# A change to a kernel

A Trainium2 kernel in raw Bass. Each change is traced through the code before it is run; then its result is given, and at the end why.

## The inputs

The reference program's inputs, by name, type and shape:

~~~text
x: float32 [16, 64, 256]
ctx_1024: float32 [16, 1601, 256]
L0_xattn_Wq: float32 [256, 256]
L0_xattn_bq: float32 [256]
L0_xattn_Wk: float32 [256, 256]
L0_xattn_bk: float32 [256]
L0_xattn_Wv: float32 [256, 256]
L0_xattn_bv: float32 [256]
L0_xattn_Wo: float32 [256, 256]
L0_xattn_bo: float32 [256]
L0_attn_weight_q: float32 [256, 256]
L0_attn_weight_k: float32 [256, 256]
L0_attn_weight_v: float32 [256, 256]
L0_attn_theta: float32 [256]
L0_ffn_in_proj_w: float32 [768, 256]
L0_ffn_in_proj_b: float32 [768]
L0_ffn_out_proj_w: float32 [256, 256]
L0_ffn_out_proj_b: float32 [256]
L0_ffn_ln1_g: float32 [256]
L0_ffn_ln1_b: float32 [256]
L0_ffn_ln2_g: float32 [256]
L0_ffn_ln2_b: float32 [256]
L0_ffn_wg: float32 [256, 8]
L0_ffn_w1: float32 [8, 256, 1024]
L0_ffn_b1: float32 [8, 1024]
L0_ffn_w2: float32 [8, 1024, 256]
L0_ffn_b2: float32 [8, 256]
L1_xattn_norm_w: float32 [256]
L1_xattn_norm_b: float32 [256]
L1_xattn_norm1_w: float32 [256]
L1_xattn_norm1_b: float32 [256]
L1_xattn_Wq: float32 [256, 256]
L1_xattn_bq: float32 [256]
L1_xattn_Wk: float32 [256, 256]
L1_xattn_bk: float32 [256]
L1_xattn_Wv: float32 [256, 256]
L1_xattn_bv: float32 [256]
L1_xattn_Wo: float32 [256, 256]
L1_xattn_bo: float32 [256]
L1_attn_input_weights: float32 [256, 256]
L1_attn_xis: float32 [256]
L1_attn_proj_matrix: float32 [256, 256]
L1_ffn_q_node_w: float32 [15, 256]
L1_ffn_q_node_b: float32 [15]
L1_ffn_q_w1: float32 [16, 256, 64]
L1_ffn_q_b1: float32 [16, 64]
L1_ffn_q_w2: float32 [16, 64, 256]
L1_ffn_q_b2: float32 [16, 256]
L1_ffn_k_node_w: float32 [15, 256]
L1_ffn_k_node_b: float32 [15]
L1_ffn_k_w1: float32 [16, 256, 64]
L1_ffn_k_b1: float32 [16, 64]
L1_ffn_k_w2: float32 [16, 64, 256]
L1_ffn_k_b2: float32 [16, 256]
L1_ffn_v_node_w: float32 [15, 256]
L1_ffn_v_node_b: float32 [15]
L1_ffn_v_w1: float32 [16, 256, 64]
L1_ffn_v_b1: float32 [16, 64]
L1_ffn_v_w2: float32 [16, 64, 256]
L1_ffn_v_b2: float32 [16, 256]
~~~

## The kernel

This version passes the check below. Parts that the changes do not touch are left out, as marked.

~~~python
from contextlib import ExitStack
import concourse.bass as bass
import math
import numpy as np
from concourse import mybir
F32 = mybir.dt.float32
BF16 = mybir.dt.bfloat16
F32R = mybir.dt.float32r
ALU = mybir.AluOpType
ACT = mybir.ActivationFunctionType
X = mybir.AxisListType.X
XY = mybir.AxisListType.XY
B, L, D = 16, 64, 256
S = 1601
P = 128
N = B * L
NT = N // P
KD = D // P
NC = -(-S // P)
# ... lines 20 to 25 left out
EPS = 1e-5
H0, HD0 = 4, 64
E, CAP, FF = 8, N // 8, 1024
# ... lines 29 to 31 left out
RESIDENT = 4
H1, HD1 = 16, 16
NLEAF, NNODE, DEPTH, TREES = 16, 15, 4, 3
HALF = N // 2
# ... lines 36 to 54 left out
class Signals:
# ... lines 56 to 61 left out
    def close(self):
        self.nc.clear_and_free_semaphores(list(self.made.values()))
        self.nc.all_engine_barrier()
class Core:
    def __init__(self, nc, ctx):
        self.nc, self.sig = nc, None
        self.psum = ctx.enter_context(nc.psum_tensor("psum", [P, 8, 512], F32))
        self.params, self.packs = {}, {}
    def tensor(self, ctx, name, shape, dt=F32):
        return ctx.enter_context(self.nc.sbuf_tensor(name, shape, dt))
    def phase(self, build, *args):
        self.sig = Signals(self.nc)
# ... lines 74 to 83 left out
    def p(self, name):
        return self.params[name]
# ... lines 86 to 89 left out
def norm_vector(dve, sig, tag, scratch, src, dst, ready=(), gain=None, shift=None):
    stats, moments, var, std, rstd = scratch
    for s, v in ready:
        dve.wait_ge(s, v)
    for t in range(NT):
        dve.bn_stats(stats[:, t, :], src[:, t, :]).then_inc(sig(f"{tag}_stats"), 1)
    for t in range(NT):
        dve.wait_ge(sig(f"{tag}_stats"), t + 1)
        dve.bn_aggr(moments[:, t, :], stats[:, t, :]).then_inc(sig(f"{tag}_moments"), 1)
    dve.wait_ge(sig(f"{tag}_moments"), NT)
    dve.tensor_scalar(var[:, :], moments[:, :, 1], EPS, None, ALU.add).then_inc(sig(f"{tag}_var"), 1)
    dve.wait_ge(sig(f"{tag}_std"), 1)
    dve.reciprocal(rstd[:, :], std[:, :]).then_inc(sig(f"{tag}_rstd"), 1)
    dve.wait_ge(sig(f"{tag}_rstd"), 1)
    for t in range(NT):
        dve.tensor_scalar(dst[:, t, :], src[:, t, :], moments[:, t, 0:1], rstd[:, t:t + 1],
                          ALU.subtract, ALU.mult).then_inc(sig(f"{tag}_out"), 1)
    if gain is not None:
        dve.wait_ge(sig(f"{tag}_out"), NT)
        for t in range(NT):
            dve.tensor_tensor(dst[:, t, :], dst[:, t, :], gain, ALU.mult).then_inc(sig(f"{tag}_gained"), 1)
# ... lines 111 to 116 stand in the diff
def turn_tensor(pe, core, tag, src, first, ready, free=()):
    for s, v in free:
# ... lines 119 to 131 left out
def turn_scalar(act, core, tag, dst, first, group=False, affine=None):
# ... lines 133 to 142 left out
def turn_vector(dve, core, tag, dst, first, group=False, affine=None):
# ... lines 144 to 153 left out
def project_tensor(pe, core, tag, weight, src, first, src_tag, free=(), ready=()):
# ... lines 155 to 164 left out
def project_scalar(act, core, tag, dst, first, bias=None, scale=1.0):
    for c in range(2):
        act.wait_ge(core.sig(f"{tag}_ps"), 2 * c + 1)
        b = 0.0 if bias is None else bias[:, 0:1]
        act.activation(dst[:, 0, c * HALF:(c + 1) * HALF], core.psum[:, first + 2 * c, :],
                       ACT.Identity, bias=b, scale=scale).then_inc(core.sig(f"{tag}_a"), 1)
def project_vector(dve, core, tag, dst, first, bias, op=ALU.add):
    for c in range(2):
        dve.wait_ge(core.sig(f"{tag}_ps"), 2 * c + 2)
        dve.tensor_scalar(dst[:, 1, c * HALF:(c + 1) * HALF], core.psum[:, first + 2 * c + 1, :],
                          bias[:, 1:2], None, op).then_inc(core.sig(f"{tag}_d"), 1)
def both(sig, tag, v=2):
    return [(sig(f"{tag}_a"), v), (sig(f"{tag}_d"), v)]
def rows_tensor(pe, core, tag, src, weight, first, waits):
# ... lines 179 to 193 left out
def phase_topk_read(core, x, drams, cR, cstats):
    nc, sig, ps = core.nc, core.sig, core.psum
    with ExitStack() as ctx:
# ... lines 197 to 199 left out
        stats, moments, var, std, rstd = scratch_of(core, ctx, "a_ln")
# ... lines 201 to 212 left out
        negmax = core.tensor(ctx, "a_negmax", [P, 2])
        fence = core.tensor(ctx, "a_fence", [P, 1])
        total = core.tensor(ctx, "a_total", [P, NT])
        inv = core.tensor(ctx, "a_inv", [P, NT])
# ... lines 217 to 221 left out
        row, shift = spare[:, 2 * KD * D:2 * KD * D + D], spare[:, 2 * KD * D + D:2 * KD * D + 2 * D]
        block = ctx.enter_context(nc.Block())
# ... lines 224 to 227 left out
        SETS = [(FIRST,), (FIRST - 1,), (3, 4, 5), (0, 1, 2)]
# ... lines 229 to 242 left out
        def _(pool):
            pool.memset(probs[:, :, S:], 0.0).then_inc(sig("a_padded"), 1)
            pool.wait_ge(sig("a_pa1_in"), 16)
            pool.tensor_copy(bvs[:, :, :], core.p("l0_bv").unsqueeze(2).broadcast_to([P, KD, P])).then_inc(sig("a_bvs"), 1)
            def subtract(n):
                pool.wait_ge(sig("a_exp"), n + 1)
                pool.wait_ge(sig("a_gone"), n + 1)
                pool.tensor_tensor(probs[:, n % 2, 0:S], probs[:, n % 2, 0:S], left[:, n % 2, :], ALU.subtract)\
                    .then_inc(sig("a_probs"), 1)
            def add_out(n):
                pool.wait_ge(sig("a_out"), n + 1)
                pool.tensor_tensor(x[:, TILE[n], :], x[:, TILE[n], :], read[:, TILE[n], :], ALU.add).then_inc(sig("a_x"), 1)
            for n in range(3):
                subtract(n)
            pool.wait_ge(sig("a_row"), 1)
            pool.tensor_tensor(shift, row, core.p("l0_bo"), ALU.add).then_inc(sig("a_shift"), 1)
            pool.wait_ge(sig("a_ln_out"), NT)
            pool.wait_ge(sig("a_shift"), 1)
            pool.tensor_tensor(x[:, :, :], x[:, :, :], shift.unsqueeze(1).broadcast_to([P, NT, D]), ALU.add)\
                .then_inc(sig("a_biased"), 1)
            pool.wait_ge(sig("a_biased"), 1)
            for n in range(3, LAST):
                subtract(n)
                add_out(n - 3)
            for n in range(LAST - 3, LAST):
                add_out(n)
        @block.sync
        def _(sp):
# ... lines 271 to 298 left out
        def _(pe):
# ... lines 300 to 312 left out
            def bias(g):
# ... lines 314 to 336 left out
            def turn_probs(n, g):
                u = n % 2
                if g == 0:
                    if n < LAST:
                        pe.wait_ge(sig("a_probs"), n + 1)
                    else:
                        pe.wait_ge(sig("a_last_probs"), 1)
                if n or g >= 2:
                    pe.wait_ge(sig("a_probsT"), 4 * n + g - 1)
                elif g == 0:
                    taken(pe, "keyqT", len(SETS) - 1)
                    pe.wait_ge(sig("a_padded"), 1)
                for c in range(4 * g, min(4 * g + 4, NC)):
                    last = pe.transpose(ps[0:ROWS, T_BANK + g % 2, (c % 4) * P:(c % 4 + 1) * P],
                                        probs[:, u, c:NC * ROWS:NC], core.p("ident"))
                last.then_inc(sig("a_probsT_ps"), 1)
# ... lines 353 to 457 left out
        def _(act):
            def take(g, k, bank, dst, tag, bias=None):
                act.wait_ge(sig(f"{tag}_ps"), 2 * g + k + 1)
                act.activation(dst[:, k, cols_of(g)], ps[:, bank + k, 0:len(SETS[g]) * P], ACT.Identity,
                               bias=0.0 if bias is None else bias[:, k:k + 1]).then_inc(sig(f"{tag}_a"), 1)
# ... lines 463 to 483 left out
            def exp_left(n):
# ... lines 485 to 489 left out
                act.activation(picked[:, :], best[:, u, :, :].rearrange("p r e -> p (r e)"), ACT.Exp,
                               bias=negmax[:, u:u + 1], accum_out=total[:, n:n + 1]).then_inc(sig("a_total"), 1)
# ... lines 492 to 572 left out
        def _(dve):
# ... lines 574 to 588 left out
            def take(g, bank, dst, tag, bias=None):
                dve.wait_ge(sig(f"{tag}_ps"), 2 * g + 2)
                out, src = dst[:, 1, cols_of(g)], ps[:, bank + 1, 0:len(SETS[g]) * P]
# ... lines 592 to 599 left out
            def choose(n):
# ... lines 601 to 605 left out
                for r in range(ROUNDS):
                    src = scores[:, u, :] if r == 0 else left[:, u, :]
# ... lines 608 to 641 left out
def row_stats(dve, cR, cstats, first, chunks=range(2 * NC)):
    for i in chunks:
        b, c = first + i // NC, i % NC
        last = dve.bn_stats(cstats[:, b * NC + c, :], cR[:, (NT - 1 - b // 2) % 2, b % 2, c, :])
    return last
def phase_retention(core, x, drams, cR, cstats):
    nc, sig, ps = core.nc, core.sig, core.psum
    with ExitStack() as ctx:
        scratch = scratch_of(core, ctx, "b_ln")
# ... lines 651 to 657 left out
        rstd = core.tensor(ctx, "b_rstd", [P, RESIDENT, NC])
        sT = core.tensor(ctx, "b_sT", [P, NT, P])
        rowvar = rstd[:, :, :].rearrange("p b c -> p (b c)")
        block = ctx.enter_context(nc.Block())
        @block.sync
        def _(sp):
            sp.wait_ge(sig("b_rstd"), 1)
            sp.dma_start(drams["row_stds"][0:RESIDENT].rearrange("b (p c) -> p b c", c=NC), rstd[:, :, :])\
              .then_inc(sig("b_stds_out"), 16)
            sp.wait_ge(sig("b_stds_out"), 16)
        @block.tensor
        def _(pe):
            turn_tensor(pe, core, "b_xnT", xn, 0, [(sig("b_ln_out"), True)])
            project_tensor(pe, core, "b_qT", core.w("ret_wq"), xnT, 4, "b_xnT")
            project_tensor(pe, core, "b_kT", core.w("ret_wk"), xnT, 0, "b_xnT", free=both(sig, "b_xnT"))
            rows_tensor(pe, core, "b_v", xnT, core.w("ret_wv"), 4, both(sig, "b_qT"))
            for s, n in both(sig, "b_kT"):
                pe.wait_ge(s, n)
            for t in range(NT):
                for k in range(KD):
                    last = pe.matmul(ps[:, t // 4, (t % 4) * P:(t % 4 + 1) * P], kT[:, k, t * P:(t + 1) * P],
                                     qT[:, k, t * P:(t + 1) * P], start=(k == 0), stop=(k == KD - 1))
                if t % 4 == 3:
                    last.then_inc(sig("b_sT_ps"), 1)
            pe.wait_ge(sig("b_v"), NT // 2)
            for t in range(NT):
                pe.wait_ge(sig("b_sT"), t // 4 + 1)
                last = pe.matmul(ps[:, 4 + t // 2, (t % 2) * D:(t % 2 + 1) * D], sT[:, t, :], v[:, t, :],
                                 start=True, stop=True)
                if t % 2:
                    last.then_inc(sig("b_out_ps"), 1)
        @block.scalar
        def _(act):
            act.activation(theta[:, :], core.p("ret_theta"), ACT.Exp, scale=0.0).then_inc(sig("b_theta"), 1)
            norm_scalar(act, sig, "b_ln", scratch)
            turn_scalar(act, core, "b_xnT", xnT, 0)
            act.wait_ge(sig("b_theta"), 1)
            project_scalar(act, core, "b_qT", qT, 4, scale=theta[:, 0:1])
            project_scalar(act, core, "b_kT", kT, 0, scale=theta[:, 0:1])
            for i in range(NT // 2):
                act.wait_ge(sig("b_v_ps"), i + 1)
                act.activation(v[:, 2 * i:2 * i + 2, :], two(ps[:, 4 + i, :]), ACT.Copy).then_inc(sig("b_v"), 1)
            act.wait_ge(sig("b_rowvar"), 1)
            act.activation(diff[:, :], rowvar, ACT.Sqrt).then_inc(sig("b_rowstd"), 1)
        @block.vector
        def _(dve):
# ... lines 704 to 707 left out
            for i, (tag, dst, bank) in enumerate((("b_qT", qT, 5), ("b_qT", qT, 7), ("b_kT", kT, 1), ("b_kT", kT, 3))):
                c = i % 2
                dve.wait_ge(sig(f"{tag}_ps"), 2 * c + 2)
                dve.tensor_scalar(dst[:, 1, c * HALF:(c + 1) * HALF], ps[:, bank, :], theta[:, 1:2], None, ALU.mult)                   .then_inc(sig(f"{tag}_d"), 1)
# ... lines 712 to 728 left out
            for i in range(2):
                dve.wait_ge(sig("b_sT_ps"), i + 1)
                dve.tensor_tensor(sT[:, 4 * i:4 * i + 4, :], ps[:, i, :].rearrange("p (t n) -> p t n", t=4), decay,
                                  ALU.mult).then_inc(sig("b_sT"), 1)
# ... lines 733 to 737 left out
            dve.reciprocal(rowvar, diff[:, :]).then_inc(sig("b_rstd"), 1)
def phase_moe(core, x, drams):
    with ExitStack() as ctx:
        w1 = core.tensor(ctx, "moe_w1", [P, RING, KD, FF])
        w2 = core.tensor(ctx, "moe_w2", [P, RING, FC, D])
        y1 = core.tensor(ctx, "moe_in", [P, NT, D])
# ... lines 744 to 751 left out
def phase_mha(core, x, y1, w1, w2, drams):
    nc, sig, ps = core.nc, core.sig, core.psum
    G, J = 8, 8
    with ExitStack() as ctx:
        params = core.load_pack(ctx, "pb1")
        scratch = scratch_of(core, ctx, "m_ln")
        scratch2 = scratch_of(core, ctx, "m_ln2")
        xf = core.tensor(ctx, "m_xf", [P, NT, D])
        xfT = core.tensor(ctx, "m_xfT", [P, KD, N])
        qT = core.tensor(ctx, "m_qT", [P, KD, N])
        kT = core.tensor(ctx, "m_kT", [P, KD, N])
# ... lines 763 to 769 stand in the diff
        negmax = core.tensor(ctx, "m_negmax", [P, 2, H0])
        total = core.tensor(ctx, "m_total", [P, 2, H0])
        inv = core.tensor(ctx, "m_inv", [P, 2, H0])
        block = ctx.enter_context(nc.Block())
        def group(T, g):
            return T[:, :, :].rearrange("p k (l n) -> p k l n", l=B)[:, :, :, J * g:J * g + J]
        @block.sync
        def _(sp):
            sp.dma_start(params[:, :], drams["pb1"]).then_inc(sig("m_params_in"), 16)
# ... lines 779 to 784 stand in the diff
            turn_tensor(pe, core, "m_xfT", xf, 0, [(sig("m_ln_out"), True)])
            project_tensor(pe, core, "m_qT", core.w("mha_wqT"), xfT, 4, "m_xfT", ready=both(sig, "m_xfT"))
# ... lines 787 to 798 stand in the diff
                for h in range(H0):
                    r = 64 * (h % 2)
                    last = pe.matmul(ps[:, 2 * (g % 2) + h % 2, (h // 2) * P:(h // 2 + 1) * P], qT[r:r + 64, h // 2, g * P:(g + 1) * P],
# ... lines 802 to 814 stand in the diff
                    pe.wait_ge(sig("m_oT_d"), g - 1)
                for q in range(H0):
                    h, r = 2 * (q % 2) + q // 2, 64 * (q // 2)
                    last = pe.matmul(ps[r:r + 64, 6 + g % 2, (h // 2) * P:(h // 2 + 1) * P],
                                     vG[:, g, h * HD0:(h + 1) * HD0], probT[:, g % 2, q, :],
                                     start=True, stop=True, tile_position=(0, r))
                last.then_inc(sig("m_oT_ps"), 1)
            for sm, n in both(sig, "m_kT"):
# ... lines 823 to 830 stand in the diff
            rows_tensor(pe, core, "m_proj", oT, core.w("mha_woT"), 0, both(sig, "m_oT", G) + [(sig("m_probT"), G)])
        @block.scalar
        def _(act):
            norm_scalar(act, sig, "m_ln", scratch)
            turn_scalar(act, core, "m_xfT", xfT, 0, group=True)
            act.wait_ge(sig("m_params_in"), 16)
# ... lines 837 to 844 stand in the diff
                    exps(g + 1)
                act.wait_ge(sig("m_probT_ps"), g + 1)
                act.activation(probT[:, g % 2, :, :], ps[:, 4 + g % 2, :], ACT.Copy).then_inc(sig("m_probT"), 1)
                act.wait_ge(sig("m_oT_ps"), g + 1)
                act.activation(group(oT, g)[:, 0, :, :], ps[:, 6 + g % 2, 0:P].rearrange("p (l j) -> p l j", j=J),
                               ACT.Copy).then_inc(sig("m_oT_a"), 1)
            norm_scalar(act, sig, "m_ln2", scratch2)
        @block.vector
        def _(dve):
            norm_vector(dve, sig, "m_ln", scratch, x, xf)
            turn_vector(dve, core, "m_xfT", xfT, 0, group=True)
            dve.wait_ge(sig("m_params_in"), 16)
            project_vector(dve, core, "m_qT", qT, 4, core.p("mha_bq"))
            project_vector(dve, core, "m_kT", kT, 0, core.p("mha_bk"))
            bv = core.p("mha_bv").unsqueeze(1).broadcast_to([P, 2, D])
            for i in range(G // 2):
                dve.wait_ge(sig("m_vG_ps"), i + 1)
                dve.tensor_tensor(vG[:, 2 * i:2 * i + 2, :], two(ps[:, 4 + i, :]), bv, ALU.add).then_inc(sig("m_vG"), 1)
            mask = core.p("mha_mask").unsqueeze(1).broadcast_to([P, 2, 2 * P])
# ... lines 864 to 914 stand in the diff
        scratch = scratch_of(core, ctx, "c_ln")
        y1T = core.tensor(ctx, "c_y1T", [P, KD, N])
        logit = core.tensor(ctx, "c_logit", [P, NT, E])
        tmp = core.tensor(ctx, "c_tmp", [P, NT, E])
        pref = core.tensor(ctx, "c_pref", [P, NT, E])
        oneh = core.tensor(ctx, "c_oneh", [P, NT, E])
# ... lines 921 to 925 left out
        gate, slot = col[:, 0, :], col[:, 1, :]
        place = core.tensor(ctx, "c_place", [P, NT, E * CAP], F32R)
        placeT = core.tensor(ctx, "c_placeT", [P, E, N], F32R)
# ... lines 929 to 934 stand in the diff
        def experts(eng, hidden, output):
            hidden(0, 0, first=True)
# ... lines 937 to 939 left out
            with eng.Fori(1, E // RING) as i:
# ... lines 941 to 948 left out
        def _(sp):
            with sp.Fori(1, E // RING) as i:
                for u in range(RING):
                    sp.wait_ge(sig("c_y_ps"), RING * (i - 1) + u + 1)
                    load_expert(sp, sig, w1, w2, drams, bass.ds(RING * i + u, 1), u)
        @block.gpsimd
        def _(pool):
            for t in range(NT):
# ... lines 957 to 962 stand in the diff
            pe.wait_ge(sig("c_params_in"), 16)
            for c in range(2):
                for s, n in both(sig, "c_y1T", c + 1):
# ... lines 966 to 978 left out
            for t in range(NT):
                pe.wait_ge(sig("c_y1L"), t + 1)
                pe.wait_ge(sig("c_place"), t + 1)
                for k in range(KD):
                    for c in range(2):
                        for h in range(2):
                            last = pe.matmul(ps[:, 2 * k + c, :], part[h][:, t, k * P:(k + 1) * P],
# ... lines 986 to 1001 stand in the diff
                pe.wait_ge(sig(f"c_w1_in{u}"), 16 * i + 16)
                for q in range(2):
# ... lines 1004 to 1010 left out
            def output(i, u, first=False):
# ... lines 1012 to 1017 left out
                    last = pe.matmul(ps[:, 2 + u % 2, 0:D], hT[:, u % 2, f, :], w2[:, u, f, :], start=(f == 0),
                                     stop=(f == FC - 1))
# ... lines 1020 to 1026 stand in the diff
                        last = pe.matmul(ps[:, 4 + t // 2, (t % 2) * D:(t % 2 + 1) * D],
                                         placeT[:, e, t * P:(t + 1) * P], part[h][:, e, :],
                                         start=(e == 0 and h == 0), stop=(e == E - 1 and h == 1))
                if t % 2:
                    last.then_inc(sig("c_back_ps"), 1)
        @block.scalar
        def _(act):
            for t in range(NT):
                act.activation(part[0][:, t, :], y1[:, t, :], ACT.Copy).then_inc(sig("c_y1H"), 1)
            turn_scalar(act, core, "c_y1T", y1T, 0)
            act.wait_ge(sig("c_params_in"), 16)
            for dst, name in ((triB, "moe_tri"), (onesB, "moe_ones")):
# ... lines 1039 to 1048 stand in the diff
            turn_vector(dve, core, "c_y1T", y1T, 0)
            wide = lambda a: a.unsqueeze(2).broadcast_to([P, NT, E])
            row = lambda name: core.p(name).unsqueeze(1).broadcast_to([P, NT, E])
            small = [0]
            def step(ins):
                small[0] += 1
# ... lines 1055 to 1060 stand in the diff
            step(dve.tensor_tensor(pref[:, :, :], logit[:, :, :], wide(col[:, 2, :]), ALU.is_equal))
            step(dve.tensor_tensor(pref[:, :, :], pref[:, :, :], row("moe_prefer"), ALU.mult))
            step(dve.tensor_reduce(col[:, 3, :], pref[:, :, :], X, ALU.max))
            dve.tensor_tensor(onehB[:, :, :], pref[:, :, :], wide(col[:, 3, :]), ALU.is_equal)\
               .then_inc(sig("c_onehB"), 1)
            dve.tensor_tensor(oneh[:, :, :], pref[:, :, :], wide(col[:, 3, :]), ALU.is_equal).then_inc(sig("c_oneh"), 1)
            dve.tensor_tensor(tmp[:, :, :], logit[:, :, :], wide(col[:, 2, :]), ALU.subtract).then_inc(sig("c_less"), 1)
# ... lines 1068 to 1071 left out
            step(dve.tensor_tensor(tmp[:, :, :], oneh[:, :, :], row("moe_base"), ALU.mult))
            step(dve.tensor_reduce(col[:, 5, :], tmp[:, :, :], X, ALU.add))
            dve.wait_ge(sig("c_count_ps"), 1)
            step(dve.tensor_tensor(tmp[:, :, :], ps[:, 5, 0:NT * E].rearrange("p (t e) -> p t e", t=NT),
                                   oneh[:, :, :], ALU.mult))
            step(dve.tensor_reduce(col[:, 6, :], tmp[:, :, :], X, ALU.add))
            step(dve.tensor_scalar(col[:, 7, :], col[:, 6, :], float(CAP), float(4 * E * CAP), ALU.is_gt, ALU.mult))
            step(dve.scalar_tensor_tensor(col[:, 3, :], col[:, 6, :], -1.0, col[:, 5, :], ALU.add, ALU.add))
            dve.tensor_tensor(slot, col[:, 3, :], col[:, 7, :], ALU.add).then_inc(sig("c_slot"), 1)
            dve.wait_ge(sig("c_slot"), 1)
# ... lines 1082 to 1091 stand in the diff
                n = RING * i + u
                if not (first and u < 2):
                    dve.wait_ge(sig("c_y_ps"), n - 1)
                for q in range(2):
                    dve.wait_ge(sig("c_hT_ps"), 2 * n + q + 1)
# ... lines 1097 to 1102 stand in the diff
                at = bass.ds(n, 1)
                if not (first and u < 2):
# ... lines 1105 to 1111 left out
                dve.tensor_tensor(low, y[:, u % 2, :], high.bitcast(F32), ALU.subtract).then_inc(sig("c_yL"), 1)
            experts(dve, hidden, output)
            for t in range(NT):
# ... lines 1115 to 1124 stand in the diff
    CHUNKS = [(0, 4), (4, 7), (7, 10), (10, NC)]
    SPANS = [(P * a, min(P * z, SE) - P * a) for a, z in CHUNKS]
# ... lines 1127 to 1130 left out
    UPPER = [("k", 1, 0), ("k", 1, 1), ("k", 1, 2), ("k", 1, 3), ("v", 4, 0), ("v", 5, 0), ("v", 6, 0)]
    ORDER = LOWER + UPPER
# ... lines 1133 to 1146 stand in the diff
    LAST_P, LAST_D = len(POOL_ADDS), len(VECTOR_ADDS)
    TILES = [(0,), (4, 5, 6, 7), (1, 2, 3)]
    FIRST_TOPS = {9: (0, 1), 10: (2, 3), 11: (4, 5, 6, 7), 12: (8, 9, 10, 11), 13: (12, 13), 14: (14, 15)}
    S_BANK, M_BANK, V_BANK, F_BANK = 0, 2, 4, 6
    PRODUCTS = [(0, 0), (0, 1), (1, 0)]
# ... lines 1152 to 1157 left out
    with ExitStack() as ctx:
# ... lines 1159 to 1168 left out
        row_stats, row_moments = (core.tensor(ctx, f"d_row_{name}", [P, NC, n]) for name, n in (("stats", 6), ("moments", 2)))
        row_std, eps = core.tensor(ctx, "d_row_std", [P, NC]), core.tensor(ctx, "d_eps", [P, 1])
        scratch, scratch3 = (scratch_of(core, ctx, f"d_ln{i}") for i in (0, 2))
        gain, spread, std2 = (core.tensor(ctx, f"d_{name}", [P, NT]) for name in ("gain", "spread", "std2"))
# ... lines 1173 to 1191 left out
        negmax = core.tensor(ctx, "d_negmax", [P, 4])
# ... lines 1193 to 1206 left out
        block = ctx.enter_context(nc.Block())
# ... lines 1208 to 1220 left out
        def _(sp):
# ... lines 1222 to 1337 left out
        def low_rows(eng, b, q, done="d_rowlows"):
            s0, w = SPANS[q]
            wait(eng, "d_rows", 4 * b + q + 1)
            eng.tensor_tensor(rowsT[:, 1, :, s0:s0 + w], raw[:, :, s0:s0 + w],
                              rowsT[:, 0, :, s0:s0 + w].bitcast(F32), ALU.subtract).then_inc(sig(done), 1)
# ... lines 1343 to 1348 left out
        def _(pool):
            pool.memset(eps[:, :], EPS).then_inc(sig("d_eps"), 1)
# ... lines 1351 to 1353 left out
            pool.tensor_scalar(half[:, :, :], core.p("parity").unsqueeze(2).broadcast_to([P, 2, L]), HD1 ** -0.5, None,
                               ALU.mult).then_inc(sig("d_masks"), 1)
            pool.wait_ge(sig("d_masks"), 1)
            pool.tensor_copy(mask[:, :, :], core.p("parity").unsqueeze(2).broadcast_to([P, 2, L])).then_inc(sig("d_masks"), 1)
            pool.wait_ge(sig("d_masks"), 2)
            def own_queries(b, m):
# ... lines 1360 to 1367 left out
                pool.tensor_tensor(own[:, m, :, :], QT[:, m, cols].unsqueeze(1).broadcast_to([P, 2, L]), half[:, :, :],
                                   ALU.mult).then_inc(sig("d_own_whole"), 1)
            def own_lows(b, m):
                n = 2 * b + m
                wait(pool, "d_ownH", n + 1)
                pool.tensor_tensor(ownHL[:, m, 1, :], own[:, m, :, :].rearrange("p h q -> p (h q)"),
                                   ownHL[:, m, 0, :].bitcast(F32), ALU.subtract).then_inc(sig("d_own"), 1)
# ... lines 1375 to 1440 left out
        def _(pe):
# ... lines 1442 to 1449 left out
            for w, col in (("l1_wk", 0), ("l1_wv", 2)):
                for m in range(KD):
                    for k in range(KD):
# ... lines 1453 to 1459 stand in the diff
                if ORDER[before[1]][0] == "k":
                    wait(pe, "d_lows", KEYS * before[0] + key_number(before[1]))
                else:
                    wait(pe, "d_fill", FILLS * before[0] + before[1] + 1)
                if kind == "k":
# ... lines 1465 to 1467 left out
                    steps = [(k, a, c) for k in range(KD) for a, c in PRODUCTS]
                    for k, a, c in steps:
                        last = pe.matmul(ps[:, bank, 0:w], wk[:, a, k, j * P:(j + 1) * P], rowsT[:, c, k, s0:s0 + w],
                                         start=((k, a, c) == steps[0]), stop=((k, a, c) == steps[-1]))
                else:
                    for c in range(2 * j, min(2 * j + 2, NC)):
# ... lines 1474 to 1484 stand in the diff
                if v == 0:
                    wait(pe, f"d_queries_in{m}", 48 * (b + 1))
                    wait(pe, "d_shift", n)
                if v % 4 == 0:
                    wait(pe, f"d_stack_in{m}{j}", 48 * (b + 1))
                wait(pe, "d_top", TOPS * n + v - 1)
                pe.matmul(ps[:, M_BANK + v % 2, 0:w], queries[0:96, m, j, :], stack[0:96, m, j, s0:s0 + w],
                          start=True, stop=True).then_inc(sig("d_top_ps"), 1)
            def shift(b, m):
                n = 2 * b + m
                wait(pe, "d_negmax", n + 1)
                pe.matmul(ps[MARKS, M_BANK, 0:P], negmax[:, :], core.p("ident"), start=True, stop=True,
                          tile_position=(0, 96)).then_inc(sig("d_negmax_ps"), 1)
# ... lines 1498 to 1534 left out
            def batch(i, u, rows=True, fills=True):
                b = 2 * i + u
                first = b == 0
                for m in range(2):
                    nxt = (b, 1) if m == 0 else (b + 1, 0)
                    ahead = fills or m == 0
                    for g, chunks in enumerate(GROUPS):
# ... lines 1542 to 1553 stand in the diff
                        if g:
                            for c in GROUPS[g - 1]:
                                weigh(b, u, m, c)
                        elif m or not first:
# ... lines 1558 to 1564 stand in the diff
                for k in range(KD):
                    for i, t in enumerate(tiles):
                        last = pe.transpose(ps[:, first + k, i * P:(i + 1) * P], nat[:, t, k * P:(k + 1) * P],
                                            core.p("ident"))
# ... lines 1569 to 1619 left out
        def _(act):
            def rows_of(b, q):
# ... lines 1622 to 1627 left out
                act.activation(rowsT[:, 0, :, s0:s0 + w], raw[:, :, s0:s0 + w], ACT.Copy).then_inc(sig("d_rows"), 1)
            def take_fill(b, u, n):
# ... lines 1630 to 1636 left out
                else:
                    c = 2 * j
                    if c + 1 < NC:
                        act.activation(val[:, u, c:c + 2, :], two(ps[:, bank, :]), ACT.Copy).then_inc(sig("d_fill"), 1)
                    else:
                        act.activation(val[0:SL, u, c, :], ps[0:SL, bank, 0:D], ACT.Copy).then_inc(sig("d_fill"), 1)
# ... lines 1643 to 1670 left out
            def row_stds(done):
                act.wait_ge(sig("d_row_moments"), 2 * done + 2)
                wait(act, "d_row_std_out", 16 * done)
                act.activation(row_std[:, :], row_moments[:, :, 1], ACT.Ln, bias=eps[:, 0:1]).then_inc(sig("d_row_ln"), 1)
                act.wait_ge(sig("d_row_ln"), done + 1)
                act.activation(row_std[:, :], row_std[:, :], ACT.Exp, scale=-0.5).then_inc(sig("d_row_std"), 1)
# ... lines 1677 to 1685 left out
            def turn(tiles, first, tag, v):
                act.wait_ge(sig(f"{tag}_ps"), 2 * v - 1)
                cols = slice(tiles[0] * P, (tiles[-1] + 1) * P)
                act.activation(natT[:, 0, cols], ps[:, first, 0:len(tiles) * P], ACT.Identity,
                               bias=core.p("n_bcol")[:, 0:1], scale=core.p("n_wcol")[:, 0:1]).then_inc(sig(f"{tag}_a"), 1)
            def project(tiles, first, tag, v):
                act.wait_ge(sig(f"{tag}_ps"), 2 * v - 1)
                cols = slice(tiles[0] * P, (tiles[-1] + 1) * P)
                act.activation(QT[:, 0, cols], ps[:, first, 0:len(tiles) * P], ACT.Identity,
                               bias=core.p("l1_bq")[:, 0:1]).then_inc(sig(f"{tag}_a"), 1)
# ... lines 1696 to 1744 left out
        def _(dve):
            stats, moments, var, std, rstd = scratch
# ... lines 1747 to 1850 left out
            def batch(i, u, rows=True, fills=True):
                b = 2 * i + u
                first = b == 0
                for m in range(2):
                    nxt = (b, 1) if m == 0 else (b + 1, 0)
# ... lines 1856 to 1927 left out
def phase_tail(core, x, drams, out):
    nc, sig, ps = core.nc, core.sig, core.psum
    HC = 8
    with ExitStack() as ctx:
        core.load_pack(ctx, "pe")
        core.load_pack(ctx, "pf")
        scratch = scratch_of(core, ctx, "e_ln")
        stats, moments, var, std, rstd = scratch_of(core, ctx, "f_ln")
# ... lines 1936 to 1961 left out
        s, s1 = (raw[:, 1, (2 + i) * N:(3 + i) * N].rearrange("p (i t n) -> p i t n", i=2, t=4) for i in range(2))
        prob = raw[:, 0, 0:N].rearrange("p (i t n) -> p i t n", i=2, t=4)
        probT = raw[:, 0, N:2 * N].rearrange("p (t n) -> p t n", t=NT)
        negmax = core.tensor(ctx, "f_negmax", [P, NT])
        total = core.tensor(ctx, "f_total", [P, NT])
        inv = core.tensor(ctx, "f_inv", [P, NT])
        b1 = core.p("ff_b1").rearrange("p (j c) -> p j c", j=TREES)
        b2 = [core.tensor(ctx, f"f_b2{c}", [LEAVES, 3 * D], F32R) for c in "HL"]
        PRODUCTS = [(0, 0), (0, 1), (1, 0)]
# ... lines 1971 to 1992 left out
        block = ctx.enter_context(nc.Block())
# ... lines 1994 to 2175 left out
            def turn_probs(i):
                pe.wait_ge(sig("f_prob"), i + 1)
                if i == 0:
                    pe.wait_ge(sig("f_val"), 2)
                for q in range(4):
                    last = pe.transpose(ps[:, 4 + i, q * P:(q + 1) * P], prob[:, i, q, :], core.p("ident"))
                last.then_inc(sig("f_probT_ps"), 1)
# ... lines 2183 to 2389 left out
        core = Core(nc, ctx)
# ... lines 2391 to 2474 left out
    ctx = a["ctx_1024"]
# ... lines 2476 to 2498 left out
~~~

## The check

Each version is built for the chip and then run in the instruction-level simulator with its race detector on. The run must end, and the outputs must be finite and agree with the reference within bounds. A version can fail by a data race, a semaphore race, a deadlock, NaN or inf, wrong values, a read of memory that it has not written, or a refusal by the build. The simulator fills memory that was never written with NaN and refuses most reads of bytes that still belong to an earlier tile. The race detector takes semaphore waits and drains, with what follows from them, as order. Queue order serves between TensorE's matmuls and transposes, except in the row-tile case below; on another engine it does not order a compute instruction's write after an earlier compute instruction's read, whatever the distance. It also counts as data races, when nothing orders them, two engines on one PSUM bank and 32-partition quadrant, reads included; two matmuls from different row tiles of one tiling mode into one bank and quadrant; and two Pool instructions in which different Q7 cores both read or both write the same 16 partitions, the cores being counted from each operand's start partition. A wait on an engine's compute instruction covers its earlier compute instructions. Most reads of SBUF or PSUM bytes last written under another tensor's name are refused, padding included.

## Change 1, to the kernel above

~~~diff
--- before.py
+++ after.py
@@ -111,6 +111,27 @@
         for t in range(NT):
             dve.wait_ge(sig(f"{tag}_gained"), t + 1)
             dve.tensor_tensor(dst[:, t, :], dst[:, t, :], shift, ALU.add).then_inc(sig(f"{tag}_shifted"), 1)
+def moments_of(dve, sig, tag, scratch, src, tiles):
+    stats, moments = scratch[0], scratch[1]
+    for t in tiles:
+        dve.bn_stats(stats[:, t, :], src[:, t, :]).then_inc(sig(f"{tag}_stats"), 1)
+    for t in tiles:
+        dve.wait_ge(sig(f"{tag}_stats"), t + 1)
+        dve.bn_aggr(moments[:, t, :], stats[:, t, :]).then_inc(sig(f"{tag}_moments"), 1)
+def gained_norm(dve, sig, tag, scratch, src, dst, gain, shift):
+    _, moments, var, std, rstd = scratch
+    dve.wait_ge(sig(f"{tag}_moments"), NT)
+    dve.tensor_scalar(var[:, :], moments[:, :, 1], EPS, None, ALU.add).then_inc(sig(f"{tag}_var"), 1)
+    for t in range(NT):
+        dve.scalar_tensor_tensor(src[:, t, :], src[:, t, :], moments[:, t, 0:1], gain, ALU.subtract, ALU.mult)\
+           .then_inc(sig(f"{tag}_gained"), 1)
+    dve.wait_ge(sig(f"{tag}_std"), 1)
+    dve.reciprocal(rstd[:, :], std[:, :]).then_inc(sig(f"{tag}_rstd"), 1)
+    dve.wait_ge(sig(f"{tag}_rstd"), 1)
+    for t in range(NT):
+        dve.wait_ge(sig(f"{tag}_gained"), t + 1)
+        dve.scalar_tensor_tensor(dst[:, t, :], src[:, t, :], rstd[:, t:t + 1], shift(t), ALU.mult, ALU.add)\
+           .then_inc(sig(f"{tag}_shifted"), 1)
 def norm_scalar(act, sig, tag, scratch):
     act.wait_ge(sig(f"{tag}_var"), 1)
     act.activation(scratch[3][:, :], scratch[2][:, :], ACT.Sqrt).then_inc(sig(f"{tag}_std"), 1)
@@ -763,7 +784,6 @@
         vG = core.tensor(ctx, "m_vG", [P, G, D])
         oT = core.tensor(ctx, "m_oT", [P, KD, N])
         s = core.tensor(ctx, "m_s", [P, 2, H0, P])
-        s1 = core.tensor(ctx, "m_s1", [P, 2, H0, P])
         prob = core.tensor(ctx, "m_prob", [P, 2, H0, P])
         probn = core.tensor(ctx, "m_probn", [P, 2, H0, P])
         probT = core.tensor(ctx, "m_probT", [P, 2, H0, P])
@@ -779,6 +799,21 @@
             sp.dma_start(core.packs["pc"][:, :], drams["pc"]).then_inc(sig("c_params_in"), 16)
             for u in range(RING):
                 load_expert(sp, sig, w1, w2, drams, bass.ds(u, 1), u)
+        @block.gpsimd
+        def _(pool):
+            pool.wait_ge(sig("m_params_in"), 16)
+            pool.wait_ge(sig("m_xfT_ps"), 2 * KD)
+            pool.tensor_tensor(xf[:, :, :], xf[:, :, :], core.p("mha_bo").unsqueeze(1).broadcast_to([P, NT, D]), ALU.add)\
+                .then_inc(sig("m_biased"), 1)
+            for g in range(G):
+                u = g % 2
+                pool.wait_ge(sig("m_inv"), g + 1)
+                pool.wait_ge(sig("m_prob"), H0 * (g + 1))
+                if g >= 2:
+                    pool.wait_ge(sig("m_probT_ps"), g - 1)
+                pool.tensor_tensor(probn[:, u, :, :], prob[:, u, :, :],
+                                   inv[:, u, :].unsqueeze(2).broadcast_to([P, H0, P]), ALU.mult)\
+                    .then_inc(sig("m_probn"), 1)
         @block.tensor
         def _(pe):
             pe.wait_ge(sig("m_params_in"), 16)
@@ -787,12 +822,14 @@
             project_tensor(pe, core, "m_kT", core.w("mha_wkT"), xfT, 0, "m_xfT", free=both(sig, "m_xfT"))
             for sm, n in both(sig, "m_qT"):
                 pe.wait_ge(sm, n)
-            for g in range(G):
+            def group_values(g):
                 for k in range(KD):
                     last = pe.matmul(ps[:, 4 + g // 2, (g % 2) * D:(g % 2 + 1) * D], xfT[:, k, g * P:(g + 1) * P],
                                      core.w("mha_wvT")[:, k, :], start=(k == 0), stop=(k == KD - 1))
                 if g % 2:
                     last.then_inc(sig("m_vG_ps"), 1)
+            for g in range(2):
+                group_values(g)
             def scores(g):
                 if g >= 2:
                     pe.wait_ge(sig("m_s"), g - 1)
@@ -802,13 +839,14 @@
                                      kT[r:r + 64, h // 2, g * P:(g + 1) * P], start=True, stop=True,
                                      tile_position=(r, 0))
                 last.then_inc(sig("m_s_ps"), 1)
-            def values(g):
+            def turn_probs(g):
                 pe.wait_ge(sig("m_probn"), g + 1)
                 if g >= 2:
                     pe.wait_ge(sig("m_probT"), g - 1)
                 for h in range(H0):
                     last = pe.transpose(ps[:, 4 + g % 2, h * P:(h + 1) * P], probn[:, g % 2, h, :], core.p("ident"))
                 last.then_inc(sig("m_probT_ps"), 1)
+            def values(g):
                 pe.wait_ge(sig("m_probT"), g + 1)
                 if g >= 2:
                     pe.wait_ge(sig("m_oT_a"), g - 1)
@@ -823,8 +861,11 @@
                 pe.wait_ge(sm, n)
             scores(0)
             scores(1)
+            for g in range(2, G):
+                group_values(g)
             pe.wait_ge(sig("m_vG"), G // 2)
             for g in range(G):
+                turn_probs(g)
                 if g + 2 < G:
                     scores(g + 2)
                 values(g)
@@ -837,8 +878,14 @@
             project_scalar(act, core, "m_qT", qT, 4, core.p("mha_bq"))
             project_scalar(act, core, "m_kT", kT, 0, core.p("mha_bk"))
             def exps(g):
-                act.wait_ge(sig("m_s1"), g + 1)
-                act.activation(prob[:, g % 2, :, :], s1[:, g % 2, :, :], ACT.Exp).then_inc(sig("m_prob"), 1)
+                u = g % 2
+                act.wait_ge(sig("m_negmax"), g + 1)
+                if g >= 2:
+                    act.wait_ge(sig("m_probn"), g - 1)
+                    act.wait_ge(sig("m_inv"), g - 1)
+                for h in range(H0):
+                    act.activation(prob[:, u, h, :], s[:, u, h, :], ACT.Exp, bias=negmax[:, u, h:h + 1],
+                                   accum_out=total[:, u, h:h + 1]).then_inc(sig("m_prob"), 1)
             exps(0)
             for g in range(G):
                 if g + 1 < G:
@@ -864,51 +911,43 @@
             def masked(g):
                 u = g % 2
                 dve.wait_ge(sig("m_s_ps"), g + 1)
+                if g >= 2:
+                    dve.wait_ge(sig("m_prob"), H0 * (g - 1))
                 dve.scalar_tensor_tensor(s[:, u, :, :].rearrange("p (r m) n -> p r (m n)", r=2),
                                          ps[:, 2 * u:2 * u + 2, 0:2 * P],
                                          HD0 ** -0.5, mask, ALU.mult, ALU.add).then_inc(sig("m_s"), 1)
                 dve.wait_ge(sig("m_s"), g + 1)
                 dve.tensor_reduce(negmax[:, u, :], s[:, u, :, :], X, ALU.max, negate=True)\
                    .then_inc(sig("m_negmax"), 1)
-                dve.wait_ge(sig("m_negmax"), g + 1)
+            def inverse(g):
+                u = g % 2
+                dve.wait_ge(sig("m_prob"), H0 * (g + 1))
                 if g >= 2:
-                    dve.wait_ge(sig("m_prob"), g - 1)
-                dve.tensor_tensor(s1[:, u, :, :], s[:, u, :, :],
-                                  negmax[:, u, :].unsqueeze(2).broadcast_to([P, H0, P]), ALU.add)\
-                   .then_inc(sig("m_s1"), 1)
-            def normed(g):
-                u = g % 2
-                dve.wait_ge(sig("m_prob"), g + 1)
-                dve.tensor_reduce(total[:, u, :], prob[:, u, :, :], X, ALU.add).then_inc(sig("m_total"), 1)
-                dve.wait_ge(sig("m_total"), g + 1)
+                    dve.wait_ge(sig("m_probn"), g - 1)
                 dve.reciprocal(inv[:, u, :], total[:, u, :]).then_inc(sig("m_inv"), 1)
-                dve.wait_ge(sig("m_inv"), g + 1)
-                if g >= 2:
-                    dve.wait_ge(sig("m_probT_ps"), g - 1)
-                dve.tensor_tensor(probn[:, u, :, :], prob[:, u, :, :],
-                                  inv[:, u, :].unsqueeze(2).broadcast_to([P, H0, P]), ALU.mult)\
-                   .then_inc(sig("m_probn"), 1)
             def out(g):
                 dve.wait_ge(sig("m_oT_ps"), g + 1)
                 dve.wait_ge(sig("m_oT_a"), g + 1)
                 dve.tensor_copy(group(oT, g)[:, 1, :, :], ps[:, 6 + g % 2, P:2 * P].rearrange("p (l j) -> p l j", j=J))\
                    .then_inc(sig("m_oT_d"), 1)
-            masked(0)
+            for g in range(2):
+                masked(g)
             for g in range(G):
-                if g + 1 < G:
-                    masked(g + 1)
-                normed(g)
-                if g:
-                    out(g - 1)
+                if g >= 2:
+                    out(g - 2)
+                inverse(g)
+                if g + 2 < G:
+                    masked(g + 2)
+            out(G - 2)
             out(G - 1)
+            dve.wait_ge(sig("m_biased"), 1)
             for i in range(NT // 2):
                 dve.wait_ge(sig("m_proj_ps"), i + 1)
                 dve.tensor_tensor(y1[:, 2 * i:2 * i + 2, :], two(ps[:, i, :]), xf[:, 2 * i:2 * i + 2, :], ALU.add)\
                    .then_inc(sig("m_res"), 1)
-            for t in range(NT):
-                dve.wait_ge(sig("m_res"), t // 2 + 1)
-                dve.tensor_tensor(y1[:, t, :], y1[:, t, :], core.p("mha_bo"), ALU.add).then_inc(sig("m_y"), 1)
-            norm_vector(dve, sig, "m_ln2", scratch2, y1, y1, [(sig("m_y"), NT)], core.p("ln1_g"), core.p("ln1_b"))
+                dve.wait_ge(sig("m_res"), i + 1)
+                moments_of(dve, sig, "m_ln2", scratch2, y1, range(2 * i, 2 * i + 2))
+            gained_norm(dve, sig, "m_ln2", scratch2, y1, y1, core.p("ln1_g"), lambda t: core.p("ln1_b"))
 def phase_experts(core, x, y1, w1, w2, drams):
     nc, sig, ps = core.nc, core.sig, core.psum
     with ExitStack() as ctx:
@@ -929,6 +968,9 @@
         part = [core.tensor(ctx, f"c_part{c}", [P, NT, D], F32R) for c in "HL"]
         disp = core.tensor(ctx, "c_disp", [P, KD, E * CAP])
         hT = core.tensor(ctx, "c_hT", [P, 2, FC, CAP])
+        spread = core.tensor(ctx, "c_spread", [P, NT, P])
+        number = core.tensor(ctx, "c_number", [P, 1])
+        numbers = core.tensor(ctx, "c_numbers", [P, E])
         y = y1T[:, 0, 0:2 * D].rearrange("p (u d) -> p u d", u=2)
         y2 = y1T[:, :, :].rearrange("p k n -> p (k n)").rearrange("p (t d) -> p t d", t=NT)
         block = ctx.enter_context(nc.Block())
@@ -957,6 +999,9 @@
                 pool.wait_ge(sig("c_y1H"), t + 1)
                 pool.tensor_tensor(part[1][:, t, :], y1[:, t, :], part[0][:, t, :].bitcast(F32), ALU.subtract)\
                     .then_inc(sig("c_y1L"), 1)
+            pool.wait_ge(sig("c_params_in"), 16)
+            pool.tensor_tensor(x[:, :, :], x[:, :, :], core.p("ln2_b").unsqueeze(1).broadcast_to([P, NT, D]), ALU.add)\
+                .then_inc(sig("c_biased"), 1)
         @block.tensor
         def _(pe):
             turn_tensor(pe, core, "c_y1T", y1, 0, [])
@@ -986,16 +1031,13 @@
                                              place[:, t, c * HALF:(c + 1) * HALF], start=(t == 0 and h == 0),
                                              stop=(t == NT - 1 and h == 1))
             last.then_inc(sig("c_disp_ps"), 1)
-            def turn_place(e, c, n):
-                if n >= 2:
-                    pe.wait_ge(sig("c_placeT"), n - 1)
-                for j in range(4):
-                    last = pe.transpose(ps[:, 6 + n % 2, j * P:(j + 1) * P],
-                                        place[:, 4 * c + j, e * CAP:(e + 1) * CAP].bitcast(F32), core.p("ident"))
-                last.then_inc(sig("c_placeT_ps"), 1)
-            for n in range(2 * E):
-                turn_place(n // 2, n % 2, n)
-            pe.wait_ge(sig("c_disp"), 4)
+            pe.wait_ge(sig("c_spread"), NT)
+            for t in range(NT):
+                last = pe.matmul(ps[:, 6 + t // 4, (t % 4) * P:(t % 4 + 1) * P], core.p("moe_ones"), spread[:, t, :],
+                                 start=True, stop=True)
+            last.then_inc(sig("c_slots_ps"), 1)
+            for s, n in both(sig, "c_disp"):
+                pe.wait_ge(s, n)
             pe.wait_ge(sig("c_slot"), 1)
             def hidden(i, u, first=False):
                 n = RING * i + u
@@ -1020,7 +1062,7 @@
                 last.then_inc(sig("c_y_ps"), 1)
             experts(pe, hidden, output)
             pe.wait_ge(sig("c_yL"), E)
-            pe.wait_ge(sig("c_placeT"), 2 * E)
+            pe.wait_ge(sig("c_placeT"), E)
             for t in range(NT):
                 for e in range(E):
                     for h in range(2):
@@ -1039,10 +1081,9 @@
                 act.activation(dst[:, :], core.p(name), ACT.Copy).then_inc(sig("c_countB"), 1)
             act.wait_ge(sig("c_less"), 1)
             act.activation(expl[:, :, :], tmp[:, :, :], ACT.Exp).then_inc(sig("c_expl"), 1)
-            for n in range(2 * E):
-                act.wait_ge(sig("c_placeT_ps"), n + 1)
-                act.activation(placeT[:, n // 2, (n % 2) * HALF:(n % 2 + 1) * HALF], ps[:, 6 + n % 2, :], ACT.Copy)\
-                   .then_inc(sig("c_placeT"), 1)
+            act.wait_ge(sig("c_disp_ps"), 1)
+            for c in range(2):
+                act.activation(disp[:, 0, c * HALF:(c + 1) * HALF], ps[:, c, :], ACT.Copy).then_inc(sig("c_disp_a"), 1)
             norm_scalar(act, sig, "c_ln", scratch)
         @block.vector
         def _(dve):
@@ -1055,6 +1096,12 @@
                 ins.then_inc(sig("c_small"), 1)
                 dve.wait_ge(sig("c_small"), small[0])
             dve.wait_ge(sig("c_params_in"), 16)
+            dve.tensor_tensor(spread[:, 0, :], core.p("ident"), core.p("moe_iota")[:, 0:P], ALU.mult)\
+               .then_inc(sig("c_numbers"), 1)
+            dve.wait_ge(sig("c_numbers"), 1)
+            dve.tensor_reduce(number[:, :], spread[:, 0, :], X, ALU.add).then_inc(sig("c_numbers"), 1)
+            dve.wait_ge(sig("c_numbers"), 2)
+            dve.tensor_scalar(numbers[:, :], core.p("moe_base"), number[:, 0:1], None, ALU.add).then_inc(sig("c_numbers"), 1)
             dve.wait_ge(sig("c_logit_ps"), 1)
             step(dve.tensor_copy(logit[:, :, :], ps[:, 4, 0:NT * E].rearrange("p (t e) -> p t e", t=NT)))
             step(dve.tensor_reduce(col[:, 2, :], logit[:, :, :], X, ALU.max))
@@ -1082,10 +1129,12 @@
             for t in range(NT):
                 dve.tensor_scalar(place[:, t, :], core.p("moe_iota"), slot[:, t:t + 1], None, ALU.is_equal)\
                    .then_inc(sig("c_place"), 1)
+            for t in range(NT):
+                dve.tensor_scalar(spread[:, t, :], core.p("ident"), slot[:, t:t + 1], None, ALU.mult)\
+                   .then_inc(sig("c_spread"), 1)
             dve.wait_ge(sig("c_disp_ps"), 1)
-            for k in range(KD):
-                for c in range(2):
-                    dve.tensor_copy(disp[:, k, c * HALF:(c + 1) * HALF], ps[:, 2 * k + c, :]).then_inc(sig("c_disp"), 1)
+            for c in range(2):
+                dve.tensor_copy(disp[:, 1, c * HALF:(c + 1) * HALF], ps[:, 2 + c, :]).then_inc(sig("c_disp_d"), 1)
             b1 = core.p("moe_b1").rearrange("p (e f) -> p e f", e=E)
             b2 = core.p("moe_b2").rearrange("p (e d) -> p e d", e=E)
             def hidden(i, u, first=False):
@@ -1097,6 +1146,11 @@
                     bias = b1[:, bass.ds(n, 1), 4 * q:4 * q + 4].rearrange("p a f -> p (a f)")
                     dve.tensor_tensor(hT[:, u % 2, 4 * q:4 * q + 4, :], ps[:, q, :].rearrange("p (f n) -> p f n", f=4),
                                       bias.unsqueeze(2).broadcast_to([P, 4, CAP]), ALU.add).then_inc(sig("c_hT"), 1)
+                if first and u == 0:
+                    dve.wait_ge(sig("c_slots_ps"), 1)
+                    dve.wait_ge(sig("c_numbers"), 3)
+                dve.tensor_scalar(placeT[:, bass.ds(n, 1), :].rearrange("p e (c n) -> p (e c) n", c=2), ps[:, 6:8, :],
+                                  numbers[:, bass.ds(n, 1)], None, ALU.is_equal).then_inc(sig("c_placeT"), 1)
             def output(i, u, first=False):
                 n = RING * i + u
                 dve.wait_ge(sig("c_y_ps"), n + 1)
@@ -1115,10 +1169,11 @@
                 dve.wait_ge(sig("c_back_ps"), t // 2 + 1)
                 dve.scalar_tensor_tensor(y2[:, t, :], ps[:, 4 + t // 2, (t % 2) * D:(t % 2 + 1) * D], gate[:, t:t + 1],
                                          y1[:, t, :], ALU.mult, ALU.add).then_inc(sig("c_y2"), 1)
-            norm_vector(dve, sig, "c_ln", scratch, y2, y2, [(sig("c_y2"), NT)], core.p("ln2_g"), core.p("ln2_b"))
-            for t in range(NT):
-                dve.wait_ge(sig("c_ln_shifted"), t + 1)
-                dve.tensor_tensor(x[:, t, :], x[:, t, :], y2[:, t, :], ALU.add).then_inc(sig("c_x"), 1)
+                if t % 2:
+                    dve.wait_ge(sig("c_y2"), t + 1)
+                    moments_of(dve, sig, "c_ln", scratch, y2, range(t - 1, t + 1))
+            dve.wait_ge(sig("c_biased"), 1)
+            gained_norm(dve, sig, "c_ln", scratch, y2, x, core.p("ln2_g"), lambda t: x[:, t, :])
 def phase_heads_read(core, x, drams):
     nc, sig, ps = core.nc, core.sig, core.psum
     SE = S + S % 2
@@ -1133,14 +1188,15 @@
     FILLS, KEYS = len(ORDER), 8
     GROUPS = [(c, c + 1) if c + 1 < NC else (c,) for c in range(0, NC, 2)]
     FILL_AT = [{0: (0, 1), 1: (2, 3), 2: (4,), 3: (5,), 4: (6,), 5: (7,)},
-               {0: (8, 9), 1: (10, 11), 2: (12,), 3: (13,), 5: (14,)}]
+               {0: (8, 9), 1: (10, 11), 2: (12,), 3: (13,), 4: (14,)}]
+    BETWEEN = 3
     RELEASED = [9, 10, 13, 15]
     SCALE_AT = {0: (0,), 1: (1,), 2: (2,), 6: (3,)}
     HIGH_AT = {1: (0, 1), 3: (2,), 6: (3,)}
     LOW_AT = {1: (0,), 2: (1,), 4: (2,), 6: (3,)}
     TOPS = 16
     TOP_AT = {2: (0, 6), 3: (6, 12), 4: (12, 16)}
-    CONTEXT_AT, STDS_AT = {5: (0, 1, 2, 3), 6: (4, 5, 6)}, 3
+    CONTEXT_AT, STDS_AT = {4: (0, 1, 2, 3, 4), 5: (5, 6)}, 3
     SHIFT_AT, DEN_AT, HEADS_AT, OWN_AT, GATHER_AT = 5, 0, 1, 4, 6
     POOL_ADDS = {3: 1, 4: 2, 5: 3, 6: 4, 7: 5, 8: 6, 9: 7}
     VECTOR_ADDS = {1: 1, 10: 2, 11: 3, 12: 4}
@@ -1453,7 +1509,8 @@
                         last = pe.matmul(ps[:, V_BANK, col + m:col + m + 1], core.w(w)[:, k, m * P:(m + 1) * P],
                                          core.p("n_bcol")[:, k:k + 1], start=(k == 0), stop=(k == KD - 1))
             last.then_inc(sig("d_shift_ps"), 1)
-            def fill(b, u, n):
+            def fill(b, u, n, tops=(), nxt=None):
+                tops = list(tops)
                 bank = F_BANK + (FILLS * u + n) % 2
                 kind, j, q = ORDER[n]
                 before = (b, n - 2) if n >= 2 else (b - 1, FILLS + n - 2)
@@ -1474,11 +1531,14 @@
                         wait_lows(pe, b, quarter_of(c))
                         w = P if c < NC - 1 else SL + S % 2
                         steps = [(k, e, f) for k in range(KD) for e, f in PRODUCTS]
-                        for k, e, f in steps:
+                        for i, (k, e, f) in enumerate(steps):
+                            if i % BETWEEN == 0 and tops:
+                                find_top(*nxt, tops.pop(0))
                             last = pe.matmul(ps[0:w, bank, (c % 2) * D:(c % 2 + 1) * D],
                                              rowsT[:, f, k, c * P:c * P + w], wv[:, e, k, :],
                                              start=((k, e, f) == steps[0]), stop=((k, e, f) == steps[-1]))
                 last.then_inc(sig("d_fill_ps"), 1)
+                return tops
             def find_top(b, m, v):
                 n, j = 2 * b + m, v // 4
                 s0, w = UNITS[v % 4]
@@ -1542,12 +1602,10 @@
                         tops = list(range(*TOP_AT[g])) if ahead and g in TOP_AT else []
                         for c in chunks:
                             score(b, u, m, c)
-                        for v in tops[0:2]:
-                            find_top(*nxt, v)
                         if fills:
                             for n in FILL_AT[m].get(g, ()):
-                                fill(b + 1, 1 - u, n)
-                        for v in tops[2:4]:
+                                tops = fill(b + 1, 1 - u, n, tops, nxt)
+                        for v in tops[0:1 if fills else 3]:
                             find_top(*nxt, v)
                         if ahead and g == SHIFT_AT:
                             shift(*nxt)
@@ -1558,7 +1616,7 @@
                             weigh(*before(b, u, m), NC - 1)
                         if g == DEN_AT and (m or not first):
                             denominators(*before(b, u, m)[::2])
-                        for v in tops[4:6]:
+                        for v in tops[1 if fills else 3:]:
                             find_top(*nxt, v)
             def turn(tiles, first, tag, v):
                 pe.wait_ge(sig("d_ln1_out"), tiles[-1] + 1)
~~~

### Trace

1. Diff in order:
- `moments_of`, `gained_norm`: new DVE helpers; `_stats`, `_moments`, `_var`, `_gained`, `_rstd`, `_shifted`.
- MHA: `s1` dropped; Pool adds `mha_bo` to `xf` and writes `probn`; PE splits V into `group_values` (banks 4 to 7) and `values` into `turn_probs` (4, 5) and `values` (6, 7); Act does exp with bias `negmax` and `accum_out=total`; DVE keeps `masked`, `inverse`, `out`; the tail uses the new helpers.
- Experts: new `spread` (4096 B per partition), `number`, `numbers`; Pool adds `ln2_b` to `x`; ones-matmul into banks 6, 7 replaces the `place` transposes; `disp` split between Act and DVE; DVE builds `placeT` per expert; the tail uses the helpers with `dst=x`.
- Heads: `FILL_AT`, `CONTEXT_AT`, `BETWEEN=3`; tops woven into value fills.

2. Helper arithmetic. The first pass gives (src - mean) * gain; the second multiplies by rstd and adds shift. This equals the old result. Does the in-place write of `src` race with `bn_stats`? Each `bn_aggr` waits `_stats` at t+1, and `gained_norm` waits `_moments` at NT = 8, so every stats read is done. The second pass waits `_gained` t+1 and `_rstd` 1. Act gets `_var` and gives `_std`.

3. `xf` on Pool. PE transposes read `xf`; Pool waits `m_xfT_ps` at 2 * KD = 4. The increments inside `turn_tensor` are left out; 2 halves times 2 k agrees with the four banks, and with `2 * v - 1` style waits elsewhere. PE itself waited `m_ln_out`, so the DVE writes are covered. The final reader is DVE after `m_biased`. `mha_bo` sits behind `m_params_in`, which Pool waits.

4. V banks. `group_values(0)`, `(1)` write bank 4 after both `m_qT` waits; 2 to 7 write banks 5, 6, 7 after scores 0 and 1, which use banks 0 to 3. `turn_probs(0)` writes bank 4 only after `m_vG` is 4, at which DVE has read banks 4 to 7. In scores the row tile r = 64 * (h % 2) goes with bank 2 * (g % 2) + h % 2, so different row tiles do not share a bank.

5. Softmax ring, u = g % 2.
- g = 0: DVE `masked(0)` writes `s[0]`, then negmax; Act waits `m_negmax` 1 and makes four exps (`m_prob` 4); DVE `inverse(0)` waits 4 and gives `m_inv` 1; Pool waits both and gives `m_probn` 1.
- g = 2: `masked(2)` waits `m_prob` H0 * 1 = 4, so Act has read `s[0]` and `negmax[0]`, and Act had itself waited the DVE reduction. `exps(2)` waits `m_probn` 1 (prob read) and `m_inv` 1 (total read). `inverse(2)` waits `m_probn` 1 (inv read). Pool waits `m_probT_ps` 1 (probn read by PE).
- g = 7: the same waits read `m_prob` 24, `m_probn` 6, `m_inv` 6, `m_probT_ps` 6. Every slot reuse is closed. `probT[u]` is rewritten by Act after `m_oT_ps` g from its previous trip.

6. Deadlock in that ring? PE: `turn_probs(0)`, `scores(2)`, `values(0)`, `turn_probs(1)`, `scores(3)`. DVE: `masked(0)`, `masked(1)`, `inverse(0)`, `masked(2)`, `inverse(1)`, `masked(3)`, `out(0)`, `inverse(2)`. `masked(2)` needs `scores(2)`, behind `turn_probs(0)`, behind `m_probn` 1, behind `inverse(0)`: issued earlier. `masked(3)` needs `values(0)` passed, which needs Act's `probT` copy 0; Act reaches it after `exps(1)`, which needs only `m_negmax` 2. `values(2)` waits `m_oT_d` 1, and `out(0)` opens DVE trip 2. For g = 7 it needs `m_oT_d` 6, and `out(5)` opens trip 7. No cycle.

7. Attention tail. The `m_proj` banks 0 to 3 wait both `m_oT` at 8, and DVE `out(7)` comes after all masked reads. `y1` gets psum + `xf` with the bias inside; stats wait `m_res` i+1. Act's last work is `norm_scalar`.

8. Slots matrix. `spread[t]` = ident * slot; ones.T times a diagonal gives slot[n] on every partition. Products are 1 times integers up to about 5120 plus zeros, so fp32 keeps them. `numbers[p, e]` = base[e] + p, since the row sum of ident * iota[0:128] is p if iota starts at 0, as `place` against slot requires. So `placeT[p, e, n]` is 1 where slot[n] = e * 128 + p, the old transpose.
The view [P, 1, 1024] becomes [P, 2, 512], matching banks 6 and 7; merging a size-1 axis is regular.
The output is F32R written by DVE, as for `place`.

9. `spread[0]` as scratch: the later slot write follows `c_numbers` 2, after the reduction. PE waits `c_spread` 8. DVE waits `c_slots_ps` and `c_numbers` 3 at expert 0. `placeT` is incremented once per expert, 8 in all; PE waits `c_placeT` E = 8 before `c_back` writes banks 4 to 7, closing the bank 6/7 reads too. Hidden uses `ps[:, q]` banks 0, 1 and output 2, 3, apart from 6 and 7.

10. `numbers[:, bass.ds(n, 1)]` is a pointer scalar with a `bass.ds` offset inside Fori. Legal? It is a [P, 1] fp32 SBUF operand; printed code slices tensor operands with `bass.ds(n, 1)` too, and the Trainium skill does not say anything against a register-held address. It remains a small build risk.

11. `disp`: Act reads banks 0, 1, DVE banks 2, 3, both after `c_disp_ps`; PE waits `c_disp_a` 2 and `c_disp_d` 2 before hidden. `x`: Pool waits `c_params_in`, DVE waits `c_biased`, then reads and writes `x[:, t, :]` in one instruction. `y2` moments wait `c_y2` t+1.

12. Space: MHA drops 4096 B; experts gain 4096 + 4 + 32 B before padding. The total cannot be formed, as RING and several tensors are left out.

13. Heads. A value fill has 6 steps per chunk, pops at 0 and 3, so 4 tops per two-chunk fill and 2 for fill 14. At g = 2: 6 tops, 4 popped, then 1 and 1. At g = 4, m = 1: 4 tops, 2 popped, then 1 and 1. Order 0 to 15 is kept. Top matmuls go to banks 2, 3, the open accumulation to 6 or 7, so no has_written bits are cleared. Without fills: 3 and 3 at g = 2 and 3, and 3 and 1 at g = 4. Prologue fills pass no tops, so `nxt=None` is never unpacked.

14. Could DVE wait for the fill that PE is inside, before freeing a top? The value fills are taken by Act in `take_fill`; tops advance by `d_top`. The DVE batch body and the consumer of `CONTEXT_AT` are left out, so this is not settled. Moving fill 14 earlier keeps its order and its release count of 15.

15. Forecast: no printed fault found. The riskiest new access is `placeT` against the `c_back` writes of banks 6, 7, closed by `pe.wait_ge(sig("c_placeT"), E)`. What remains is the `bass.ds` scalar, the space and the hidden heads order. A pass is expected.

Verdict before the run: it passes the check (chance of passing: 80 in 100).

### Result

The version passed the check. It also gave the right result on a Trainium2 chip.

## Why change 1 passed

A near version deadlocked:

~~~text
DeadlockException: Deadlock detected!
simulate(): machine quiescent with 54 timeline(s) still parked — deadlock:
  core 0 I-1888: parked on SemWait { wait: SyncWait { sync_type: semaphore, id: 112, ant_name: Some("m_inv"), wait_mode: sem_ge_imm, wait_value: Some(2), wait_reg: None }, receive_overhead_ns: 8 }
  core 0 I-2003: parked on SemWait { wait: SyncWait { sync_type: semaphore, id: 129, ant_name: Some("m_probT"), wait_mode: sem_ge_imm, wait_value: Some(1), wait_reg: None }, receive_overhead_ns: 29 }
[cut]
~~~

From that version to this one:

~~~diff
--- before.py
+++ after.py
@@ -931,9 +931,9 @@
                 dve.tensor_copy(group(oT, g)[:, 1, :, :], ps[:, 6 + g % 2, P:2 * P].rearrange("p (l j) -> p l j", j=J))\
                    .then_inc(sig("m_oT_d"), 1)
+            for g in range(2):
+                masked(g)
             for g in range(G):
                 if g >= 2:
                     out(g - 2)
-                if g < 2:
-                    masked(g)
                 inverse(g)
                 if g + 2 < G:
~~~

The place that could most easily have broken is the order of the DVE `masked` calls, because `masked(g)` counts in order. It increments `m_s` once and then executes `dve.wait_ge(sig("m_s"), g + 1)`. The printed loop `for g in range(2): masked(g)` runs `masked(0)` and `masked(1)` first, so `masked(2)` brings `m_s` to 3 and meets its own wait.

The near version called `masked(g)` inside the trip. DVE then ran `masked(0)`, `inverse(0)`, `masked(2)`. `scores(2)` needs only `m_s` 1, so `masked(2)` could start. Its increment made `m_s` 2 while its next wait asked for 3. DVE is the only engine that raises `m_s`, and `masked(1)` stood behind that wait.

The message fits. The wait on `m_inv` 2 is Pool's trip g = 1, since `inverse(1)` was never reached. The wait on `m_probT` 1 is likely PE in `values(0)`: Act owes that copy, but first runs `exps(1)`, which waits `m_negmax` 2 while only `masked(0)` had supplied one. The DVE wait on `m_s` is likely among the cut lines.

The deciding rule comes from the code: a wait for g + 1 on a semaphore that only its own queue raises needs all g + 1 increments issued before it on that queue. The chip run of this version also gave the right result.

The trace in hindsight. The forecast was right. Step 6 decided it: it listed `masked(0)`, `masked(1)`, `inverse(0)`, `masked(2)` and noted that Act's `exps(1)` "needs only `m_negmax` 2", which is the wait starved in the near version. It did not test the self-wait of `masked` on `m_s` g + 1.

Step 8 is false in "integers up to about 5120". With bases e * CAP, the largest slot is 896 + 1023 + 4096 = 6015, still exact in fp32.

Steps 3 (increments in `turn_tensor`), 8 (contents of `moe_iota`) and 14 (DVE batch body) rested on left-out lines. The result settles the doubts on the scalar `numbers[:, bass.ds(n, 1)]`, on space and on the order of the heads phase.

To carry over. When calls on one queue are reordered and each call waits for its own index plus one on a semaphore that it alone raises, count the increments already issued at each call, including the call's wait on itself.
